# A change to a kernel

A Trainium2 kernel in Tile for eight cores. Each change is traced through the code before it is run; then its result is given, and at the end why.

## The inputs

From the reference program:

~~~python
kernel_name = 'mk_adaln_d2_jaxref_r4_f7faf7'
~~~

The reference program's inputs, by name, type and shape, before any split over the cores:

~~~text
L0_attn_x: bfloat16 [8, 512, 256]
L0_attn_Wqkv: bfloat16 [768, 256]
L0_attn_Wproj: bfloat16 [256, 256]
L0_attn_bproj: bfloat16 [256]
L0_ffn_centroids: bfloat16 [8, 256]
L0_ffn_ln_g: bfloat16 [8, 256]
L0_ffn_ln_b: bfloat16 [8, 256]
L0_ffn_w1: bfloat16 [8, 1024, 256]
L0_ffn_b1: bfloat16 [8, 1024]
L0_ffn_w2: bfloat16 [8, 256, 1024]
L0_ffn_b2: bfloat16 [8, 256]
L0_c: bfloat16 [8, 256]
L0_wmod: bfloat16 [256, 1536]
L1_attn_Wq: bfloat16 [256, 256]
L1_attn_Wk: bfloat16 [256, 256]
L1_attn_Wv: bfloat16 [256, 256]
L1_attn_Wfc: bfloat16 [256, 256]
L1_ffn_Wg: bfloat16 [256, 8]
L1_ffn_W1: bfloat16 [8, 256, 512]
L1_ffn_W2: bfloat16 [8, 512, 256]
L1_c: bfloat16 [8, 256]
L1_wmod: bfloat16 [256, 1536]
~~~

## The kernel

This version passes the check below. Parts that the changes do not touch are left out, as marked.

~~~python
from contextlib import ExitStack
import concourse.bass as bass
import concourse.tile as tile
from concourse import mybir
from concourse.libnrt import PhysicalAddress, get_dma_mask_from_physical, logical_to_physical_core_id
F32 = mybir.dt.float32
F16 = mybir.dt.float16
BF16 = mybir.dt.bfloat16
I32 = mybir.dt.int32
A = mybir.AluOpType
ACT = mybir.ActivationFunctionType
X = mybir.AxisListType.X
ET = mybir.EngineType
GROUPS = [list(range(8))]
CAP = 96
# ... lines 16 to 19 left out
def input_shard_spec():
    m = ("core_a", "core_b", "hbm")
    return {
        "L0_attn_x": (m, None, None),
        "L0_c": (m, None),
        "L1_c": (m, None),
        "L0_ffn_w1": (m, None, None),
        "L0_ffn_w2": (m, None, None),
        "L0_ffn_ln_b": (m, None),
        "L0_ffn_b1": (m, None),
    }
def kernel(tc, ins, outs):
    with ExitStack() as st:
        st.enter_context(tc.manual_schedule(engines={ET.PE, ET.DVE, ET.Activation, ET.Pool, ET.SP}))
        body(tc, ins, outs, st)
def body(tc, ins, outs, st):
    nc = tc.nc
    V, S, P, G, SP = nc.vector, nc.scalar, nc.tensor, nc.gpsimd, nc.sync
    out = outs[0][:, :, :]
    ins = {k: v[tuple(slice(None) for _ in v.shape)] for k, v in ins.items()}
    cp = st.enter_context(tc.tile_pool(name="const", bufs=1))
    wk = st.enter_context(tc.tile_pool(name="work", bufs=2))
    ps = st.enter_context(tc.tile_pool(name="ps", bufs=1, space=bass.MemoryType.PSUM))
    def psum(shape, dt=F32, tag="ps", bufs=6):
        return ps.tile(shape, dt, name="p" + tag, tag=tag, bufs=bufs)
    def ct(name, shape, dt, tag=None):
        return cp.tile(shape, dt, name=name, **({"tag": tag} if tag else {}))
    S.preload_act_table_set("natural_log_exp_and_others")
    csb = ct("csb", [128, 2, 2], BF16)
    x_bf = ct("x_bf", [128, 4, 256], BF16)
    wqkv = ct("wqkv", [128, 6, 256], BF16)
    wmod = [ct("wmod0", [128, 2, 1536], BF16)]
    w1n = ct("w1n", [128, 8, 256], BF16)
    w2n = ct("w2n", [128, 2, 1024], BF16)
    wpr = ct("wpr", [128, 2, 256], BF16)
    bpT = ct("bpT", [128, 2], BF16)
    sm8 = ct("sm8", [8, 3, 256], BF16)
    brow = ct("brow", [10, 128], BF16)
    wg = ct("wg", [128, 2, 8], BF16)
    l1w = ct("l1w", [128, 4, 2, 256], BF16)
    W1 = ct("W1", [128, 8, 2, 512], BF16)
    W2 = ct("W2", [128, 8, 4, 256], BF16)
# ... lines 62 to 94 stand in the diff
    G.affine_select(out=hm0[:], in_=onesh[:].rearrange("p (h m) -> p h m", h=8), pattern=[[-16, 8], [0, 16]], compare_op=A.is_ge, fill=0.0, base=0, channel_multiplier=1)
    G.affine_select(out=hmask[:], in_=hm0[:], pattern=[[16, 8], [0, 16]], compare_op=A.is_ge, fill=0.0, base=15, channel_multiplier=-1)
    G.memset(eps6[:], 1e-6)
    G.affine_select(out=utri[:], in_=onesh[:], pattern=[[1, 128]], compare_op=A.is_gt, fill=0.0, base=0, channel_multiplier=-1)
    v0 = ct("v0", [128, 4, 2, 129], F16)
    G.memset(v0[:, :, :, 128:129], 1.0)
    iotac = ct("iotac", [128, 8, CAP], F16)
    G.iota(iotac[:], pattern=[[128, 8], [1, CAP]], base=0, channel_multiplier=0, allow_small_or_imprecise_dtypes=True)
    iotap = ct("iotap", [128, 8], F32)
    G.iota(iotap[:], pattern=[[128, 8]], base=0, channel_multiplier=1, allow_small_or_imprecise_dtypes=True)
    ebase = ct("ebase", [128, 4, 8], F32)
    G.iota(ebase[:], pattern=[[0, 4], [128, 8]], base=0, channel_multiplier=0, allow_small_or_imprecise_dtypes=True)
    desc = ct("desc", [128, 4, 8], F32)
    G.iota(desc[:], pattern=[[0, 4], [-1, 8]], base=8, channel_multiplier=0, allow_small_or_imprecise_dtypes=True)
    jf = ct("jf", [128, RADIX - 1], F32)
    G.iota(jf[:], pattern=[[1, RADIX - 1]], base=1, channel_multiplier=0, allow_small_or_imprecise_dtypes=True)
    capm = ct("capm", [128, 5], F32)
    G.iota(capm[:], pattern=[[CAP, 5]], base=CAP, channel_multiplier=0, allow_small_or_imprecise_dtypes=True)
    rbase = ct("rbase", [128, 1], F32)
    G.memset(rbase[:], 0.0)
    grid = ct("grid", [128, RADIX - 1], F32)
    gstep = ct("gstep", [128, RADIX - 1], F32)
    gwid = ct("gwid", [128, RADIX - 1], F32)
    for j in range(RADIX - 1):
        G.memset(grid[:, j:j + 1], GRID[j + 1])
        G.memset(gstep[:, j:j + 1], GRID[j + 1] - GRID[j])
        G.memset(gwid[:, j:j + 1], GRID[j + 2] - 2 * GRID[j + 1] + GRID[j])
    def ln_stats(src, mv, i):
        st6 = wk.tile([128, 6], F32, name="st6", bufs=4)
        V.bn_stats(out=st6[:], in_=src)
        V.bn_aggr(out=mv[:, i], in_=st6[:])
    def rstd(mv, r, sl=slice(0, 4)):
        S.activation(out=r[:, sl], in_=mv[:, sl, 1], func=ACT.Ln, bias=epst[:], scale=1.0)
        S.activation(out=r[:, sl], in_=r[:, sl], func=ACT.Exp, scale=-0.5)
    def normalize(dst, src, mv, r, i):
        V.tensor_scalar(out=dst, in0=src, scalar1=mv[:, i, 0:1], scalar2=r[:, i:i + 1], op0=A.subtract, op1=A.mult)
    def mvr(nm):
        return ct("mv" + nm, [128, 4, 2], F32), ct("rs" + nm, [128, 4], F32)
    def mod_evac(hT, pT, mT, jsh, jsc):
        S.activation(out=hT[:, 0, :], in_=pT[0][:], func=ACT.Identity, scale=mT[:, jsc:jsc + 1], bias=mT[:, jsh:jsh + 1])
        V.tensor_scalar(out=hT[:, 1, :], in0=pT[1][:], scalar1=mT[:, jsc + 1:jsc + 2], scalar2=mT[:, jsh + 1:jsh + 2], op0=A.mult, op1=A.add)
    sg = ct("sg", [128, 2, 2], F32)
    cf = ct("cf", [128, 2, 2], F32)
    sc = ct("sc", [128, 2, 2], F16)
    modT = [ct(f"modT{l}", [128, 12], F32) for l in range(2)]
    gat = [ct(f"gat{l}", [128, 12], F32) for l in range(2)]
    def silu(l):
        S.activation(out=sg[:, l], in_=csb[:, l], func=ACT.Exp, scale=-1.0)
        V.tensor_scalar(out=sg[:, l], in0=sg[:, l], scalar1=1.0, scalar2=None, op0=A.add)
        V.reciprocal(out=sg[:, l], in_=sg[:, l])
        V.tensor_copy(out=cf[:, l], in_=csb[:, l])
        V.tensor_mul(out=sc[:, l], in0=sg[:, l], in1=cf[:, l])
    def mods_pe(l):
        pt = psum([128, 12])
        for j in range(12):
            for k in range(2):
                P.matmul(pt[:, j:j + 1], lhsT=wmod[l][:, k, j * 128:(j + 1) * 128], rhs=sc[:, l, k:k + 1], start=(k == 0), stop=(k == 1))
        return pt
    def mods_dve(l, pt):
        mT = modT[l]
        V.tensor_copy(out=mT[:], in_=pt[:])
        V.tensor_scalar(out=mT[:, 2:4], in0=mT[:, 2:4], scalar1=1.0, scalar2=None, op0=A.add)
        V.tensor_scalar(out=mT[:, 8:10], in0=mT[:, 8:10], scalar1=1.0, scalar2=None, op0=A.add)
    def gates_dve(l):
        g = gat[l]
        sgn = wk.tile([128, 12], F32, name="sgn")
        V.tensor_scalar(out=sgn[:], in0=modT[l][:], scalar1=0.0, scalar2=2.0, op0=A.is_ge, op1=A.mult)
        V.scalar_tensor_tensor(out=g[:], in0=sgn[:], scalar=-1.0, in1=modT[l][:], op0=A.add, op1=A.mult)
        V.tensor_scalar(out=g[:], in0=g[:], scalar1=0.25, scalar2=None, op0=A.max)
        V.scalar_tensor_tensor(out=g[:], in0=sgn[:], scalar=-1.0, in1=g[:], op0=A.add, op1=A.mult)
    def row_bcast(cols):
        pb = psum([128, 128 * len(cols)])
        for j, c in enumerate(cols):
            d = wk.tile([128, 128], F16, name="rbc", bufs=4)
# ... lines 169 to 186 stand in the diff
    pT = [psum([128, 512], F16) for k in range(2)]
# ... lines 188 to 200 stand in the diff
            P.transpose(pt[:, a * 128:(a + 1) * 128], w1n[:, a, k * 128:(k + 1) * 128], idb[:])
        return pt
    def w2_tr(hf):
        pt = psum([128, 1024], BF16)
        for j in range(8):
# ... lines 206 to 211 stand in the diff
        e = wk.tile([128, 512], F16, name="phie", bufs=3)
# ... lines 213 to 298 stand in the diff
    for i2 in range(2):
        py = psum([128, 2, 256])
        for ii in range(2):
            i = i2 * 2 + ii
            for k in range(2):
                P.matmul(py[:, ii], lhsT=oT[:, k, i * 128:(i + 1) * 128], rhs=wprT[:, k], start=(k == 0), stop=False, skip_group_check=True)
            for k in range(2):
                P.matmul(py[:, ii, k * 128:(k + 1) * 128], lhsT=gabB[:, k], rhs=idh[:], start=False, stop=(k == 1), skip_group_check=True)
# ... lines 307 to 342 stand in the diff
    mod_evac(hT1, pT, modT[0], 6, 8)
    paf = psum([128, 4, 8])
# ... lines 345 to 371 stand in the diff
            P.matmul(pcum[:, i], lhsT=(utri if j == i else onesh)[:], rhs=oh[:, j], start=(j == 0), stop=(j == i))
    for j in range(4):
# ... lines 374 to 404 stand in the diff
    pacc = [psum([128, 2, 256], tag="acc", bufs=2) for _ in range(2)]
    def disp(e):
        px = psum([128, 2, CAP])
        for k in range(2):
            for i in range(4):
                P.matmul(px[:, k], lhsT=nn[:, i, k * 128:(k + 1) * 128], rhs=Pm[:, i, e * CAP:(e + 1) * CAP], start=(i == 0), stop=(i == 3))
        xe = xes[e] = wk.tile([128, 2, CAP], F16, name="xe", bufs=3)
        V.tensor_tensor(out=xe[:], in0=px[:], in1=gT[:, :, e:e + 1].broadcast_to([128, 2, CAP]), op=A.mult)
    def first(e):
        xe = xes[e]
        b1 = b1all[:, e]
        h1s[e] = []
        for f2 in range(2):
            ph = psum([128, 4, CAP])
            for f in range(4):
                fc = f2 * 4 + f
                for k in range(2):
                    P.matmul(ph[:, f], lhsT=w1all[:, e, k * 1024 + fc * 128:k * 1024 + (fc + 1) * 128], rhs=xe[:, k], start=(k == 0), stop=(k == 1))
            h1 = wk.tile([128, 4, CAP], F16, name=f"h1{f2}", bufs=3)
            h1s[e].append(h1)
            for f in range(4):
                fc = f2 * 4 + f
                if f2 == 0:
                    S.activation(out=h1[:, f], in_=ph[:, f], func=ACT.Relu, bias=b1[:, fc:fc + 1], scale=1.0)
                else:
                    V.tensor_scalar(out=h1[:, f], in0=ph[:, f], scalar1=b1[:, fc:fc + 1], scalar2=0.0, op0=A.add, op1=A.max)
    def second(e):
        py = psum([CAP, 256])
# ... lines 433 to 439 stand in the diff
    x2b = ct("x2b", [128, 4, 256], F32, tag="w2n")
    ohT = ct("ohT", [8, 4, 128], F16)
    srow = ct("srow", [128, 512], F16)
    def prep_row():
        prow = psum([128, 512])
        for i in range(4):
            dg = wk.tile([128, 128], F16, name="dg")
            V.tensor_scalar(out=dg[:], in0=idh[:], scalar1=slot[:, i:i + 1], scalar2=None, op0=A.mult)
            P.matmul(prow[:, i * 128:(i + 1) * 128], lhsT=onesh[:], rhs=dg[:], start=True, stop=True)
        S.copy(out=srow[:], in_=prow[:])
    def prep_a():
        poh = psum([8, 4, 128], F16)
        for i in range(4):
            P.transpose(poh[:, i], oh[:, i], idh[:])
        S.copy(out=ohT[:], in_=poh[:])
        prep_row()
    def prep_pt(e):
        V.tensor_scalar(out=PT[:, e], in0=srow[:CAP], scalar1=iotap[:CAP, e:e + 1], scalar2=None, op0=A.is_equal)
    def prep_b(i):
        pb = psum([128, 256])
        P.matmul(pb[:], lhsT=ohT[:, i], rhs=sm8[:, 2], start=True, stop=True)
        t = wk.tile([128, 256], F32, name="tb2")
        V.scalar_tensor_tensor(out=t[:], in0=pb[:], scalar=alpha[:, i:i + 1], in1=h16[:, i], op0=A.mult, op1=A.add)
        G.tensor_mul(out=t[:], in0=t[:], in1=gbB[:])
        G.tensor_add(out=x2b[:, i], in0=t[:], in1=x2[:, i])
    l1T = ct("l1T", [128, 2, 768], BF16, tag="wqkvT")
    wfcs = ct("wfcs", [128, 2, 256], F16, tag="wprs")
    wfcT = ct("wfcT", [128, 2, 256], F16, tag="wprT")
    def l1_mods():
        silu(1)
        pm = mods_pe(1)
        mods_dve(1, pm)
        gates_dve(1)
    def l1_w(k):
        pt = psum([128, 768], BF16)
        for j in range(3):
            for a in range(2):
                P.transpose(pt[:, (2 * j + a) * 128:(2 * j + a + 1) * 128], l1w[:, j, a, k * 128:(k + 1) * 128], idb[:])
        S.copy(out=l1T[:, k, :], in_=pt[:])
    def l1_fc():
        for a in range(2):
            V.tensor_scalar(out=wfcs[:, a], in0=l1w[:, 3, a], scalar1=gat[1][:, 4 + a:5 + a], scalar2=None, op0=A.mult)
        pt = psum([128, 2, 256], F16)
        for k in range(2):
            for a in range(2):
                P.transpose(pt[:, k, a * 128:(a + 1) * 128], wfcs[:, a, k * 128:(k + 1) * 128], idh[:])
        S.copy(out=wfcT[:], in_=pt[:])
    gb1B = ct("gb1B", [128, 256], F16)
    def l1_gb():
        pgb = row_bcast([gat[1][:, 10:11], gat[1][:, 11:12]])
# ... lines 490 to 502 stand in the diff
        if 1 <= s <= 8:
# ... lines 504 to 516 stand in the diff
            V.tensor_scalar(out=rbase[:], in0=rbase[:], scalar1=float(CAP), scalar2=None, op0=A.add)
            V.tensor_scalar(out=sl3[:], in0=posn[:, 0:4], scalar1=rbase[:], scalar2=None, op0=A.subtract)
            ng_ = wk.tile(b48, F32, name="faw")
            V.tensor_scalar(out=ng_[:], in0=sl3[:], scalar1=0.0, scalar2=1e4, op0=A.is_lt, op1=A.mult)
            V.tensor_add(out=sl3[:], in0=sl3[:], in1=ng_[:])
            V.scalar_tensor_tensor(out=sl3[:], in0=sl3[:], scalar=float(CAP), in1=ebase[:], op0=A.min, op1=A.add)
# ... lines 523 to 541 stand in the diff
    yraw = l1b[:, 8192:16384].bitcast(F16).rearrange("p (e i d) -> p e i d", e=8, i=4)
    vals = ct("vals", [128, 32], F32)
    thr = ct("thr", [128, 8], F32)
    cc = st.enter_context(tc.collective(replica_groups=GROUPS, shared_outs=[vals[:], thr[:], every], sems=4, stream="l1"))
    rstd(mv, rs)
    n16 = ct("n16c", [128, 4, 256], F16, tag="n16")
    pT = [psum([128, 512], F16) for k in range(2)]
    for i in range(4):
        normalize(n16[:, i], x3[:, i], mv, rs, i)
        for k in range(2):
            P.transpose(pT[k][:, i * 128:(i + 1) * 128], n16[:, i, k * 128:(k + 1) * 128], idh[:])
    hT2 = ct("hT2", [128, 2, 512], F16, tag="hT")
    mod_evac(hT2, pT, modT[1], 0, 2)
    prb = ct("prb", [128, 4, 16, 16, 16], F16, tag="w1all")
    qks, vps, psss, exs = {}, {}, {}, {}
    x4 = ct("x4", [128, 4, 256], F32, tag="x2")
    mv, rs = mvr("4")
    n16d = ct("n16d", [128, 4, 256], F16, tag="phik")
    hT3 = ct("hT3", [128, 2, 512], F16, tag="oT")
    plg = psum(b48, tag="acc", bufs=2)
    def at_a(i):
        pqk = psum([128, 512])
        pv = psum([128, 256])
        for k in range(2):
            P.matmul(pqk[:], lhsT=hT2[:, k, i * 128:(i + 1) * 128], rhs=l1T[:, k, 0:512], start=(k == 0), stop=(k == 1))
        for k in range(2):
            P.matmul(pv[:], lhsT=hT2[:, k, i * 128:(i + 1) * 128], rhs=l1T[:, k, 512:768], start=(k == 0), stop=(k == 1))
        qks[i] = wk.tile([128, 512], F16, name="qk", bufs=4)
        S.copy(out=qks[i][:], in_=pqk[:])
        vps[i] = wk.tile([128, 16, 16], F16, name="vp", bufs=4)
        S.copy(out=vps[i][:].rearrange("p d t -> p t d"), in_=pv[:].rearrange("p (t d) -> p t d", t=16))
    NH = 13
    def product(dst, a4, b4):
        G.tensor_mul(out=dst[:, NH:], in0=a4[:, NH:], in1=b4[:, NH:])
        V.tensor_mul(out=dst[:, :NH], in0=a4[:, :NH], in1=b4[:, :NH])
# ... lines 577 to 580 left out
    def at_c(i):
        psss[i] = psum([128, 16, 16])
        for d in range(16):
            P.matmul(psss[i][:], lhsT=idh[:], rhs=prb[:, 2 * (i % 2), :, :, d], start=(d == 0), stop=(d == 15), skip_group_check=True)
    def at_d1(i):
        ng = wk.tile([128, 16], BF16, name="ng")
        with nc.allow_low_precision(reason="softmax shift"):
            V.tensor_reduce(out=ng[:], in_=psss[i][:], axis=X, op=A.max, negate=True)
        P.matmul(psss[i][:], lhsT=idh[:], rhs=ng[:].unsqueeze(2).broadcast_to([128, 16, 16]), start=False, stop=True, skip_group_check=True)
        ex = exs[i] = wk.tile([128, 16, 16], F16, name="ex")
        S.activation(out=ex[:], in_=psss[i][:], func=ACT.Exp, scale=0.25)
    def at_d2(i):
        ex = exs[i]
        zs = wk.tile([128, 16], F32, name="zs")
        zr = wk.tile([128, 16], F32, name="zr")
        V.tensor_reduce(out=zs[:], in_=ex[:], axis=X, op=A.add)
        V.reciprocal(out=zr[:], in_=zs[:])
        V.tensor_tensor(out=ex[:], in0=ex[:], in1=zr[:].unsqueeze(2).broadcast_to([128, 16, 16]), op=A.mult)
# ... lines 599 to 601 left out
    def at_f(i):
        poT = psum([128, 2, 128])
        for hh in range(2):
            for t in range(16):
                P.matmul(poT[:, hh], lhsT=prb[:, 2 * (i % 2) + 1, hh * 8:(hh + 1) * 8, :, t], rhs=idh[:], start=(t == 0), stop=(t == 15))
        oT1 = wk.tile([128, 2, 128], F16, name="oT1")
        S.copy(out=oT1[:], in_=poT[:])
        py = psum([128, 256])
# ... lines 610 to 612 left out
    def at_g(i, py):
        V.tensor_add(out=x4[:, i], in0=py[:], in1=x3[:, i])
        ln_stats(x4[:, i], mv, i)
        rstd(mv, rs, slice(i, i + 1))
        normalize(n16d[:, i], x4[:, i], mv, rs, i)
    def at_h(i):
        pt = psum([128, 2, 128], F16)
        for k in range(2):
            P.transpose(pt[:, k], n16d[:, i, k * 128:(k + 1) * 128], idh[:])
        for k in range(2):
            S.activation(out=hT3[:, k, i * 128:(i + 1) * 128], in_=pt[:, k], func=ACT.Identity,
                         scale=modT[1][:, 8 + k:9 + k], bias=modT[1][:, 6 + k:7 + k])
# ... lines 625 to 664 left out
    V.tensor_reduce(out=lm[:], in_=plg[:], axis=X, op=A.max)
    L = ct("L", b48, F32)
    V.tensor_tensor(out=L[:], in0=plg[:], in1=bc8(lm[:]), op=A.subtract)
    pe_ = ct("pe_", b48, F32)
    S.activation(out=pe_[:], in_=L[:], func=ACT.Exp)
    lz = ct("lz", [128, 4], F32)
    V.tensor_reduce(out=lz[:], in_=pe_[:], axis=X, op=A.add)
    S.activation(out=lz[:], in_=lz[:], func=ACT.Ln)
    V.tensor_tensor(out=L[:], in0=L[:], in1=bc8(lz[:]), op=A.subtract)
    V.tensor_scalar(out=L[:], in0=L[:], scalar1=-103.9, scalar2=None, op0=A.max)
    Ls = ct("Ls", [128, 8, 4], F32)
    V.tensor_copy(out=Ls[:], in_=L[:].rearrange("p i e -> p e i"))
    S.activation(out=pe_[:], in_=L[:], func=ACT.Exp)
    S.preload_act_table_set("gelu_and_others")
    i1 = cc.remote_dma_broadcast_einops(vals[:], Ls[:].rearrange("p e i -> p (e i)"), remote_sem=cc.sems[0], rearrange="R p (S i) -> S p (R i)")
    cc.wait_inc(cc.sems[0], i1, acquire=[vals[:]])
    fin = ct("fin", [128, 4, 256], BF16, tag="x_bf")
    gate = ct("gate", b48, F32)
# ... lines 683 to 688 left out
    def mm1(e):
        for fc in range(4):
            ph = psum([128, 512])
            for k in range(2):
                P.matmul(ph[:], lhsT=W1[:, e, k, fc * 128:(fc + 1) * 128], rhs=hT3[:, k], start=(k == 0), stop=(k == 1))
            S.activation(out=g1b[:, e % 2, fc], in_=ph[:], func=ACT.Gelu)
    def mm2(e):
        res = []
        for i2 in range(2):
            py = psum([128, 2, 256])
            for ii in range(2):
                i = i2 * 2 + ii
                for fc in range(4):
                    P.matmul(py[:, ii], lhsT=g1b[:, e % 2, fc, i * 128:(i + 1) * 128], rhs=W2[:, e, fc], start=(fc == 0), stop=(fc == 3))
            res.append(py)
        return res
    def raw(e, py):
        V.tensor_copy(out=yraw[:, e, 0:2], in_=py[0][:])
        S.copy(out=yraw[:, e, 2:4], in_=py[1][:])
    def accum(e, i2):
        for i in (2 * i2, 2 * i2 + 1):
            d = wk.tile([128, 128], F16, name="dgt_", bufs=6)
            V.tensor_scalar(out=d[:], in0=idh[:], scalar1=gate[:, i, e:e + 1], scalar2=None, op0=A.mult)
            P.matmul(pfin[i2][:, i % 2], lhsT=d[:], rhs=yraw[:, e, i], start=(e == 0 and i % 2 == 0), stop=(e == 7 and i % 2 == 1), skip_group_check=True)
    def round_a(r):
# ... lines 714 to 716 left out
        else:
            cand = wk.tile([128, nj], F32, name="cand")
            V.tensor_scalar(out=cand[:], in0=jw[:, r], scalar1=lo[:], scalar2=None, op0=A.add)
        cmp = wk.tile([128, nj, 32], F16, name="cmp")
        V.tensor_tensor(out=cmp[:], in0=vals[:].unsqueeze(1).broadcast_to([128, nj, 32]), in1=cand[:].unsqueeze(2).broadcast_to([128, nj, 32]), op=A.is_ge)
        cn = wk.tile([128, nj], F16, name="cn")
        with nc.allow_low_precision(reason="counts up to 32 are exact"):
            V.tensor_reduce(out=cn[:], in_=cmp[:], axis=X, op=A.add)
# ... lines 725 to 746 left out
        V.tensor_tensor(out=seli[:], in0=L[:], in1=thr[:].unsqueeze(1).broadcast_to(b48), op=A.is_ge)
        Bv = ct("Bv", b48, F32)
        V.memset(Bv[:], -1e30)
        V.copy_predicated(out=Bv[:], mask=seli[:], data=L[:])
        am = ct("am", [128, 4], F32)
        V.tensor_reduce(out=am[:], in_=Bv[:], axis=X, op=A.max)
        noti = ct("noti", b48, I32)
        V.tensor_scalar(out=noti[:], in0=bc8(am[:]), scalar1=-1e29, scalar2=None, op0=A.is_lt)
        V.copy_predicated(out=Bv[:], mask=noti[:], data=L[:])
        bm = ct("bm", [128, 4], F32)
        V.tensor_reduce(out=bm[:], in_=Bv[:], axis=X, op=A.max)
        oh1 = ct("oh1", b48, F32)
        first_argmax(oh1[:], Bv[:], bm[:])
        V.tensor_mul(out=gate[:], in0=oh1[:], in1=pe_[:])
# ... lines 761 to 779 left out
    V.tensor_copy(out=lof[:], in_=lo[:])
    i1 = cc.remote_dma_broadcast_einops(thr[:], lof[:], remote_sem=cc.sems[1], repeat="R p f -> S p (R f)")
    cc.wait_inc(cc.sems[1], i1, acquire=[thr[:]])
# ... lines 783 to 791 left out
        for i2 in range(2):
            accum(e, i2)
    raw(6, mm2(6))
    for i2 in range(2):
        accum(5, i2)
    p7 = mm2(7)
    V.tensor_copy(out=yraw[:, 7, 0:2], in_=p7[0][:])
    S.copy(out=yraw[:, 7, 2:4], in_=p7[1][:])
    for i2 in range(2):
        accum(6, i2)
    ov = out.rearrange("r (p i) d -> p r (i d)", i=4)
    for i2 in range(2):
        accum(7, i2)
        V.tensor_add(out=fin[:, 2 * i2:2 * i2 + 2], in0=pfin[i2][:], in1=x4[:, 2 * i2:2 * i2 + 2])
        half = slice(512 * i2, 512 * i2 + 512)
        fh = fin[:, 2 * i2:2 * i2 + 2].rearrange("p i d -> p (i d)")
        for arm in tc.SwitchCoreId([ET.Pool], n=128):
# ... lines 809 to 813 left out
            if rank == 0:
                cc.wait_inc(cc.sems[2 + i2], sum(m.bit_count() for m in masks[1:]), acquire=[every[:, 1:8, half]])
            else:
                cc.remote_dma(every[:, rank, half], fh, remote_sem=cc.sems[2 + i2], pid=to.pnc, routing_id=to.rid, dma_engine_mask=masks[rank])
        SP.dma_start(out=ov[:, 0, half], in_=fh)
        SP.dma_start(out=ov[:, 1:8, half], in_=every[:, 1:8, half])
~~~

## The check

Each version is built for the chip and then run in the instruction-level simulator with its race detector on. The run must end, and the outputs must be finite and agree with the reference within bounds. A version can fail by a data race, a semaphore race, a deadlock, NaN or inf, wrong values, a read of memory that it has not written, or a refusal by the build. The simulator fills memory that was never written with NaN and refuses most reads of bytes that still belong to an earlier tile. Tile gives a tile its slot at its first write; tiles of one tag take their slots in the order in which the code first writes them, while other ready work may be reordered; a deadlock over slots is found when the kernel is built. The race detector takes semaphore waits and drains, with what follows from them, as order. Queue order serves between TensorE's matmuls and transposes, except in the row-tile case below; on another engine it does not order a compute instruction's write after an earlier compute instruction's read, whatever the distance. It also counts as data races, when nothing orders them, two engines on one PSUM bank and 32-partition quadrant, reads included; two matmuls from different row tiles of one tiling mode into one bank and quadrant; and two Pool instructions in which different Q7 cores both read or both write the same 16 partitions, the cores being counted from each operand's start partition. A wait on an engine's compute instruction covers its earlier compute instructions. Most reads of SBUF or PSUM bytes last written under another tensor's name are refused, padding included.

## Change 1, to the kernel above

~~~diff
--- before.py
+++ after.py
@@ -62,33 +62,34 @@
     SP.dma_start(out=x_bf[:], in_=ins["L0_attn_x"].rearrange("o (p i) d -> p (o i) d", i=4))
     with nc.allow_non_contiguous_dma(reason="tiny"):
         S.dma_start(out=csb[:, 0, :], in_=ins["L0_c"].rearrange("o (k p) -> p (o k)", p=128))
+    SP.dma_start(out=wqkv[:], in_=ins["L0_attn_Wqkv"].rearrange("(a p) c -> p a c", p=128))
     S.dma_start(out=wmod[0][:], in_=ins["L0_wmod"].rearrange("(k p) n -> p k n", p=128))
-    SP.dma_start(out=wqkv[:], in_=ins["L0_attn_Wqkv"].rearrange("(a p) c -> p a c", p=128))
     SP.dma_start(out=w1n[:], in_=ins["L0_ffn_w1"].rearrange("o (a p) d -> p (o a) d", p=128))
-    SP.dma_start(out=w2n[:], in_=ins["L0_ffn_w2"].rearrange("o (a p) f -> p (o a) f", p=128))
     SP.dma_start(out=brow[0:8, :], in_=ins["L0_ffn_b1"].rearrange("o (f p) -> (o f) p", p=128))
     SP.dma_start(out=brow[8:10, :], in_=ins["L0_ffn_ln_b"].rearrange("o (f p) -> (o f) p", p=128))
-    S.dma_start(out=wpr[:], in_=ins["L0_attn_Wproj"].rearrange("(a p) c -> p a c", p=128))
+    SP.dma_start(out=w2n[:], in_=ins["L0_ffn_w2"].rearrange("o (a p) f -> p (o a) f", p=128))
+    SP.dma_start(out=wpr[:], in_=ins["L0_attn_Wproj"].rearrange("(a p) c -> p a c", p=128))
     with nc.allow_non_contiguous_dma(reason="tiny"):
         SP.dma_start(out=bpT[:], in_=ins["L0_attn_bproj"].rearrange("(k p) -> p k", p=128))
-        SP.dma_start(out=csb[:, 1, :], in_=ins["L1_c"].rearrange("o (k p) -> p (o k)", p=128))
     SP.dma_start(out=sm8[:, 0], in_=ins["L0_ffn_centroids"])
     SP.dma_start(out=sm8[:, 1], in_=ins["L0_ffn_ln_g"])
     SP.dma_start(out=sm8[:, 2], in_=ins["L0_ffn_b2"])
+    with nc.allow_non_contiguous_dma(reason="tiny"):
+        SP.dma_start(out=csb[:, 1, :], in_=ins["L1_c"].rearrange("o (k p) -> p (o k)", p=128))
     SP.dma_start(out=wg[:], in_=ins["L1_ffn_Wg"].rearrange("(k p) e -> p k e", p=128))
     for j, nm in enumerate(["Wq", "Wk", "Wv", "Wfc"]):
         SP.dma_start(out=l1w[:, j], in_=ins["L1_attn_" + nm].rearrange("(a p) c -> p a c", p=128))
-    SP.dma_start(out=W1[:], in_=ins["L1_ffn_W1"].rearrange("e (k p) f -> p e k f", p=128))
-    SP.dma_start(out=W2[:], in_=ins["L1_ffn_W2"].rearrange("e (k p) d -> p e k d", p=128))
     onesh = ct("onesh", [128, 128], F16)
     idh = ct("idh", [128, 128], F16)
+    junk = ct("junk", [128, 512], F16)
     idb = ct("idb", [128, 128], BF16)
     utri = ct("utri", [128, 128], F16)
     hmask = ct("hmask", [128, 8, 16], F16)
     epst = ct("epst", [128, 1], F32)
     eps6 = ct("eps6", [128, 1], F32)
+    G.memset(onesh[:], 1.0)
+    G.memset(junk[:], 0.0)
     G.memset(epst[:], 1e-5)
-    G.memset(onesh[:], 1.0)
     G.affine_select(out=idh[:], in_=onesh[:], pattern=[[-1, 128]], compare_op=A.is_equal, fill=0.0, base=0, channel_multiplier=1)
     G.affine_select(out=idb[:], in_=onesh[:], pattern=[[-1, 128]], compare_op=A.is_equal, fill=0.0, base=0, channel_multiplier=1)
     hm0 = ct("hm0", [128, 8, 16], F16)
@@ -169,18 +170,30 @@
             V.tensor_scalar(out=d[:], in0=onesh[:], scalar1=c, scalar2=None, op0=A.mult)
             P.matmul(pb[:, j * 128:(j + 1) * 128], lhsT=d[:], rhs=idh[:], start=True, stop=True)
         return pb
+    def warm(n):
+        pj = psum([128, 512])
+        for _ in range(n):
+            P.matmul(pj[:, 0:256], lhsT=junk[:, 0:128], rhs=junk[:, 0:256], start=True, stop=True)
+    wqkvT = ct("wqkvT", [128, 2, 768], BF16)
+    w1own = ct("w1own", [128, 2064], BF16)
+    w2own = ct("w2own", [128, 8, 256], BF16)
+    w1all = ct("w1all", [128, 8, 2064], BF16)
+    w2all = ct("w2all", [128, 8, 2048], BF16)
+    n16 = ct("n16", [128, 4, 256], F16)
     mv, rs = mvr("0")
-    for i in range(4):
-        ln_stats(x_bf[:, i], mv, i)
-    rstd(mv, rs)
-    silu(0)
-    pmod = mods_pe(0)
-    wqkvT = ct("wqkvT", [128, 2, 768], BF16)
+    warm(14)
     pts = [psum([128, 768], BF16) for k in range(2)]
     for k in range(2):
         for a in (2, 3, 4, 5, 0, 1):
             P.transpose(pts[k][:, a * 128:(a + 1) * 128], wqkv[:, a, k * 128:(k + 1) * 128], idb[:])
-    n16 = ct("n16", [128, 4, 256], F16)
+    ln_stats(x_bf[:, 0], mv, 0)
+    silu(0)
+    for i in range(1, 4):
+        ln_stats(x_bf[:, i], mv, i)
+    S.copy(out=wqkvT[:, 0], in_=pts[0][:])
+    rstd(mv, rs)
+    S.copy(out=wqkvT[:, 1], in_=pts[1][:])
+    pmod = mods_pe(0)
     for i in range(4):
         normalize(n16[:, i], x_bf[:, i], mv, rs, i)
     mods_dve(0, pmod)
@@ -188,13 +201,8 @@
     for i in range(4):
         for k in range(2):
             P.transpose(pT[k][:, i * 128:(i + 1) * 128], n16[:, i, k * 128:(k + 1) * 128], idh[:])
-    S.copy(out=wqkvT[:, 0], in_=pts[0][:])
-    S.copy(out=wqkvT[:, 1], in_=pts[1][:])
     hT = ct("hT", [128, 2, 512], F16)
     mod_evac(hT, pT, modT[0], 0, 2)
-    w1own = ct("w1own", [128, 2064], BF16)
-    w2own = ct("w2own", [128, 8, 256], BF16)
-    pw = []
     def w1_tr(k):
         pt = psum([128, 1024], BF16)
         for a in range(8):
@@ -206,6 +214,24 @@
             f, a = 4 * hf + j // 2, j % 2
             P.transpose(pt[:, j * 128:(j + 1) * 128], w2n[:, a, f * 128:(f + 1) * 128], idb[:])
         return pt
+    pw1 = [w1_tr(0), w1_tr(1)]
+    V.tensor_copy(out=w1own[:, 0:1024], in_=pw1[0][:])
+    S.copy(out=w1own[:, 1024:2048], in_=pw1[1][:])
+    pbr = psum([128, 10], BF16)
+    P.transpose(pbr[:], brow[:], idb[:10, :10])
+    bcol = ct("bcol", [128, 10], BF16)
+    V.tensor_copy(out=bcol[:], in_=pbr[:])
+    cb32 = ct("cb32", [128, 8], F32)
+    def bias_pe():
+        pcv = psum([128, 8])
+        for f in range(8):
+            for k in range(2):
+                P.matmul(pcv[:, f:f + 1], lhsT=w1own[:, k * 1024 + f * 128:k * 1024 + (f + 1) * 128], rhs=bcol[:, 8 + k:9 + k], start=(k == 0), stop=(k == 1))
+        V.tensor_add(out=cb32[:], in0=pcv[:], in1=bcol[:, 0:8])
+        V.tensor_copy(out=w1own[:, 2048:2056].bitcast(F16), in_=cb32[:])
+        V.tensor_sub(out=w1own[:, 2056:2064].bitcast(F16), in0=cb32[:], in1=w1own[:, 2048:2056].bitcast(F16))
+    cw = tc.collective(replica_groups=GROUPS, shared_outs=[w1all[:], w2all[:]], sems=2, stream="w")
+    cc = cw.__enter__()
     phik = ct("phik", [128, 4, 256], F16)
     phiqT = ct("phiqT", [128, 2, 512], F16)
     def phi(dst, src, w):
@@ -213,86 +239,85 @@
         S.activation(out=e[:, :w], in_=src, func=ACT.Relu, scale=-1.0)
         S.activation(out=e[:, :w], in_=e[:, :w], func=ACT.Exp, scale=-1.0)
         V.scalar_tensor_tensor(out=dst, in0=src, scalar=0.0, in1=e[:, :w], op0=A.max, op1=A.add)
-    pks = []
-    for i in range(4):
+    def kv_proj(i):
         pk = psum([128, 512])
         for k in range(2):
             P.matmul(pk[:], lhsT=hT[:, k, i * 128:(i + 1) * 128], rhs=wqkvT[:, k, 256:768], start=(k == 0), stop=(k == 1))
         V.tensor_copy(out=v0[:, i, :, 0:128], in_=pk[:, 256:512].rearrange("p (a b) -> p a b", a=2))
         phi(phik[:, i], pk[:, 0:256], 256)
-    pq = [psum([128, 512]) for hh in range(2)]
+    def q_proj(hh):
+        pq = psum([128, 512])
+        for k in range(2):
+            P.matmul(pq[:], lhsT=wqkvT[:, k, hh * 128:(hh + 1) * 128], rhs=hT[:, k, :], start=(k == 0), stop=(k == 1))
+        phi(phiqT[:, hh], pq[:], 512)
+    kv_proj(0)
+    kv_proj(1)
+    bias_pe()
+    i1 = cc.remote_dma_broadcast_einops(w1all[:], w1own[:], remote_sem=cc.sems[0], repeat="R p f -> S p R f")
+    pw2 = w2_tr(0)
+    V.tensor_copy(out=w2own[:, 0:4, :].rearrange("p a b -> p (a b)"), in_=pw2[:])
+    kv_proj(2)
+    kv_proj(3)
+    pw2 = w2_tr(1)
+    V.tensor_copy(out=w2own[:, 4:8, :].rearrange("p a b -> p (a b)"), in_=pw2[:])
+    i2 = cc.remote_dma_broadcast_einops(w2all[:], w2own[:].rearrange("p a b -> p (a b)"), remote_sem=cc.sems[1], repeat="R p f -> S p R f")
+    q_proj(0)
+    q_proj(1)
+    gates_dve(0)
+    wprs = ct("wprs", [128, 2, 256], F16)
+    for a in range(2):
+        V.tensor_scalar(out=wprs[:, a], in0=wpr[:, a], scalar1=gat[0][:, 4 + a:5 + a], scalar2=None, op0=A.mult)
+    gab = ct("gab", [128, 2], F32)
+    V.tensor_mul(out=gab[:], in0=gat[0][:, 4:6], in1=bpT[:])
+    gabB = ct("gabB", [128, 2, 128], F16)
+    for k in range(2):
+        V.tensor_scalar(out=gabB[:, k], in0=onesh[:], scalar1=gab[:, k:k + 1], scalar2=None, op0=A.mult)
+    pkv = [psum([128, 129]) for hh in range(2)]
     for hh in range(2):
-        for k in range(2):
-            P.matmul(pq[hh][:], lhsT=wqkvT[:, k, hh * 128:(hh + 1) * 128], rhs=hT[:, k, :], start=(k == 0), stop=(k == 1))
-    pw1 = w1_tr(0)
-    phi(phiqT[:, 0], pq[0][:], 512)
-    V.tensor_copy(out=w1own[:, 0:1024], in_=pw1[:])
-    pw1 = w1_tr(1)
-    phi(phiqT[:, 1], pq[1][:], 512)
-    V.tensor_copy(out=w1own[:, 1024:2048], in_=pw1[:])
-    pbr = psum([128, 10], BF16)
-    P.transpose(pbr[:], brow[:], idb[:10, :10])
-    bcol = ct("bcol", [128, 10], BF16)
-    V.tensor_copy(out=bcol[:], in_=pbr[:])
-    pcv = psum([128, 8])
-    for f in range(8):
-        for k in range(2):
-            P.matmul(pcv[:, f:f + 1], lhsT=w1own[:, k * 1024 + f * 128:k * 1024 + (f + 1) * 128], rhs=bcol[:, 8 + k:9 + k], start=(k == 0), stop=(k == 1))
-    cb32 = ct("cb32", [128, 8], F32)
-    V.tensor_add(out=cb32[:], in0=pcv[:], in1=bcol[:, 0:8])
-    V.tensor_copy(out=w1own[:, 2048:2056].bitcast(F16), in_=cb32[:])
-    V.tensor_sub(out=w1own[:, 2056:2064].bitcast(F16), in0=cb32[:], in1=w1own[:, 2048:2056].bitcast(F16))
-    w1all = ct("w1all", [128, 8, 2064], BF16)
-    w2all = ct("w2all", [128, 8, 2048], BF16)
-    with tc.collective(replica_groups=GROUPS, shared_outs=[w1all[:], w2all[:]], sems=2, stream="w") as cc:
-        i1 = cc.remote_dma_broadcast_einops(w1all[:], w1own[:], remote_sem=cc.sems[0], repeat="R p f -> S p R f")
-        pkv = [psum([128, 129]) for hh in range(2)]
-        for hh in range(2):
-            for i in range(4):
-                P.matmul(pkv[hh][:], lhsT=phik[:, i, hh * 128:(hh + 1) * 128], rhs=v0[:, i, hh, :], start=(i == 0), stop=(i == 3))
-        kvb = [wk.tile([128, 128], F16, name="kvb") for hh in range(2)]
-        ksb = [wk.tile([128, 128], F16, name="ksb") for hh in range(2)]
-        hm = hmask[:].rearrange("p a b -> p (a b)")
-        for hh in range(2):
-            ks1 = wk.tile([128, 1], F32, name="ks1")
-            V.tensor_copy(out=ks1[:], in_=pkv[hh][:, 128:129])
-            V.tensor_scalar(out=ksb[hh][:], in0=hm, scalar1=ks1[:], scalar2=None, op0=A.mult)
-            V.tensor_mul(out=kvb[hh][:], in0=pkv[hh][:, 0:128], in1=hm)
-        pn, po = [], []
-        for hh in range(2):
-            pn.append(psum([128, 512]))
-            po.append(psum([128, 512]))
-            P.matmul(pn[hh][:], lhsT=ksb[hh][:], rhs=phiqT[:, hh], start=True, stop=True)
-            P.matmul(po[hh][:], lhsT=kvb[hh][:], rhs=phiqT[:, hh], start=True, stop=True)
-        rnt = ct("rnt", [128, 2, 512], F32, tag="x2")
-        rn = [rnt[:, hh] for hh in range(2)]
-        for hh in range(2):
-            S.activation(out=rn[hh], in_=pn[hh][:], func=ACT.Ln, bias=eps6[:], scale=1.0)
-            S.activation(out=rn[hh], in_=rn[hh], func=ACT.Exp, scale=-1.0)
-        gates_dve(0)
-        wprs = ct("wprs", [128, 2, 256], F16)
+        for i in range(4):
+            P.matmul(pkv[hh][:], lhsT=phik[:, i, hh * 128:(hh + 1) * 128], rhs=v0[:, i, hh, :], start=(i == 0), stop=(i == 3))
+    ptw = psum([128, 2, 256], F16)
+    for k in range(2):
         for a in range(2):
-            V.tensor_scalar(out=wprs[:, a], in0=wpr[:, a], scalar1=gat[0][:, 4 + a:5 + a], scalar2=None, op0=A.mult)
-        gab = ct("gab", [128, 2], F32)
-        V.tensor_mul(out=gab[:], in0=gat[0][:, 4:6], in1=bpT[:])
-        gabB = ct("gabB", [128, 2, 128], F16)
-        for k in range(2):
-            V.tensor_scalar(out=gabB[:, k], in0=onesh[:], scalar1=gab[:, k:k + 1], scalar2=None, op0=A.mult)
-        ptw = psum([128, 2, 256], F16)
-        for k in range(2):
-            for a in range(2):
-                P.transpose(ptw[:, k, a * 128:(a + 1) * 128], wprs[:, a, k * 128:(k + 1) * 128], idh[:])
-        wprT = ct("wprT", [128, 2, 256], F16)
-        V.tensor_copy(out=wprT[:], in_=ptw[:])
-        oT = ct("oT", [128, 2, 512], F16)
-        for hh in range(2):
-            V.tensor_mul(out=oT[:, hh], in0=po[hh][:], in1=rn[hh])
-        pw2 = [w2_tr(0), w2_tr(1)]
-        S.copy(out=w2own[:, 0:4, :].rearrange("p a b -> p (a b)"), in_=pw2[0][:])
-        S.copy(out=w2own[:, 4:8, :].rearrange("p a b -> p (a b)"), in_=pw2[1][:])
-        i2 = cc.remote_dma_broadcast_einops(w2all[:], w2own[:].rearrange("p a b -> p (a b)"), remote_sem=cc.sems[1], repeat="R p f -> S p R f")
-        cc.wait_inc(cc.sems[0], i1, acquire=[w1all[:]])
-        cc.wait_inc(cc.sems[1], i2, acquire=[w2all[:]])
+            P.transpose(ptw[:, k, a * 128:(a + 1) * 128], wprs[:, a, k * 128:(k + 1) * 128], idh[:])
+    kvb = [wk.tile([128, 128], F16, name="kvb") for hh in range(2)]
+    ksb = [wk.tile([128, 128], F16, name="ksb") for hh in range(2)]
+    hm = hmask[:].rearrange("p a b -> p (a b)")
+    pn, po = [], []
+    rnt = ct("rnt", [128, 2, 512], F32, tag="x2")
+    rn = [rnt[:, hh] for hh in range(2)]
+    for hh in range(2):
+        V.tensor_scalar(out=ksb[hh][:], in0=hm, scalar1=pkv[hh][:, 128:129], scalar2=None, op0=A.mult)
+        V.tensor_mul(out=kvb[hh][:], in0=pkv[hh][:, 0:128], in1=hm)
+    wprT = ct("wprT", [128, 2, 256], F16)
+    V.tensor_copy(out=wprT[:], in_=ptw[:])
+    for hh in range(2):
+        pn.append(psum([128, 512]))
+        po.append(psum([128, 512]))
+        P.matmul(pn[hh][:], lhsT=ksb[hh][:], rhs=phiqT[:, hh], start=True, stop=True)
+        P.matmul(po[hh][:], lhsT=kvb[hh][:], rhs=phiqT[:, hh], start=True, stop=True)
+    for hh in range(2):
+        S.activation(out=rn[hh], in_=pn[hh][:], func=ACT.Ln, bias=eps6[:], scale=1.0)
+        S.activation(out=rn[hh], in_=rn[hh], func=ACT.Exp, scale=-1.0)
+    oT = ct("oT", [128, 2, 512], F16)
+    for hh in range(2):
+        V.tensor_mul(out=oT[:, hh], in0=po[hh][:], in1=rn[hh])
+    cc.wait_inc(cc.sems[0], i1, acquire=[w1all[:]])
+    cc.wait_inc(cc.sems[1], i2, acquire=[w2all[:]])
+    cw.__exit__(None, None, None)
+    pt = psum([128, 4, 8], BF16)
+    for k in range(2):
+        for j in range(2):
+            P.transpose(pt[:, 2 * j + k], sm8[:, j, k * 128:(k + 1) * 128], idb[:8, :8])
+    smT = ct("smT", [128, 4, 8], F32)
+    centT = ct("centT", [128, 2, 8], BF16)
+    S.copy(out=centT[:], in_=pt[:, 0:2])
+    S.copy(out=smT[:], in_=pt[:])
+    gT = smT[:, 2:4]
+    wmod.append(ct("wmod1", [128, 2, 1536], BF16, tag="wmod0"))
+    S.dma_start(out=wmod[1][:], in_=ins["L1_wmod"].rearrange("(k p) n -> p k n", p=128))
+    S.dma_start(out=W1[:], in_=ins["L1_ffn_W1"].rearrange("e (k p) f -> p e k f", p=128))
+    S.dma_start(out=W2[:], in_=ins["L1_ffn_W2"].rearrange("e (k p) d -> p e k d", p=128))
     x2 = ct("x2", [128, 4, 256], F32, tag="x2")
     mv, rs = mvr("1")
     pys = []
@@ -307,36 +332,11 @@
         V.tensor_add(out=x2[:, 2 * i2:2 * i2 + 2], in0=py[:], in1=x_bf[:, 2 * i2:2 * i2 + 2])
         for ii in range(2):
             ln_stats(x2[:, i2 * 2 + ii], mv, i2 * 2 + ii)
+    n16 = ct("n16b", [128, 4, 256], F16, tag="n16")
+    pT = [psum([128, 512], F16) for k in range(2)]
     rstd(mv, rs)
-    scB = ct("scB", [128, 2, 128], F16)
-    for k in range(2):
-        V.tensor_scalar(out=scB[:, k], in0=onesh[:], scalar1=sg[:, 0, k:k + 1], scalar2=cf[:, 0, k:k + 1], op0=A.mult, op1=A.mult)
-    psc = psum([128, 512])
-    for k in range(2):
-        P.matmul(psc[:], lhsT=scB[:, k], rhs=wmod[0][:, k, 768:1280], start=(k == 0), stop=(k == 1))
-    shB = ct("shB", [128, 256], F16)
-    cbB = ct("cbB", [128, 256], F16)
-    S.copy(out=shB[:], in_=psc[:, 0:256])
-    S.activation(out=cbB[:], in_=psc[:, 256:512], func=ACT.Identity, bias=1.0)
-    wmod.append(ct("wmod1", [128, 2, 1536], BF16, tag="wmod0"))
-    SP.dma_start(out=wmod[1][:], in_=ins["L1_wmod"].rearrange("(k p) n -> p k n", p=128))
-    pgb = row_bcast([gat[0][:, 10:11], gat[0][:, 11:12]])
-    gbB = ct("gbB", [128, 256], F32)
-    S.copy(out=gbB[:], in_=pgb[:])
-    pt = psum([128, 4, 8], BF16)
-    for k in range(2):
-        for j in range(2):
-            P.transpose(pt[:, 2 * j + k], sm8[:, j, k * 128:(k + 1) * 128], idb[:8, :8])
-    smT = ct("smT", [128, 4, 8], F32)
-    centT = ct("centT", [128, 2, 8], BF16)
-    S.copy(out=centT[:], in_=pt[:, 0:2])
-    S.copy(out=smT[:], in_=pt[:])
-    gT = smT[:, 2:4]
-    n16 = ct("n16b", [128, 4, 256], F16, tag="n16")
     for i in range(4):
         normalize(n16[:, i], x2[:, i], mv, rs, i)
-    pT = [psum([128, 512], F16) for k in range(2)]
-    for i in range(4):
         for k in range(2):
             P.transpose(pT[k][:, i * 128:(i + 1) * 128], n16[:, i, k * 128:(k + 1) * 128], idh[:])
     hT1 = ct("hT1", [128, 2, 512], F16, tag="hT")
@@ -345,27 +345,33 @@
     for i in range(4):
         for k in range(2):
             P.matmul(paf[:, i], lhsT=hT1[:, k, i * 128:(i + 1) * 128], rhs=centT[:, k], start=(k == 0), stop=(k == 1))
+    ph16 = psum([128, 4, 256], F16)
+    for i in range(4):
+        for k in range(2):
+            P.transpose(ph16[:, i, k * 128:(k + 1) * 128], hT1[:, k, i * 128:(i + 1) * 128], idh[:])
     h16 = ct("h16", [128, 4, 256], F16, tag="phik")
     mv2, rs2 = mvr("2")
-    for i in range(4):
-        V.tensor_mul(out=h16[:, i], in0=n16[:, i], in1=cbB[:])
-        V.tensor_add(out=h16[:, i], in0=h16[:, i], in1=shB[:])
     b48 = [128, 4, 8]
     def bc8(t):
         return t.unsqueeze(2).broadcast_to(b48)
-    aff = ct("aff", b48, F32)
-    V.tensor_copy(out=aff[:], in_=paf[:])
-    mx = ct("mx", [128, 4], F32)
-    V.tensor_reduce(out=mx[:], in_=aff[:], axis=X, op=A.max)
-    def first_argmax(oh, val, mxt):
+    def first_argmax(oh, val, mxt, between=()):
+        between = list(between) + [None] * 3
         w_ = wk.tile(b48, F32, name="faw")
         m_ = wk.tile([128, 4], F32, name="fam")
         V.tensor_tensor(out=w_[:], in0=val, in1=bc8(mxt), op=A.is_equal)
+        if between[0]:
+            between[0]()
         V.tensor_mul(out=w_[:], in0=w_[:], in1=desc[:])
+        if between[1]:
+            between[1]()
         V.tensor_reduce(out=m_[:], in_=w_[:], axis=X, op=A.max)
+        if between[2]:
+            between[2]()
         V.tensor_tensor(out=oh, in0=w_[:], in1=bc8(m_[:]), op=A.is_equal)
+    mx = ct("mx", [128, 4], F32)
+    V.tensor_reduce(out=mx[:], in_=paf[:], axis=X, op=A.max)
     oh = ct("oh", b48, F16)
-    first_argmax(oh[:], aff[:], mx[:])
+    first_argmax(oh[:], paf[:], mx[:], [lambda i=i: ln_stats(ph16[:, i], mv2, i) for i in range(3)])
     pcum = psum([128, 5, 8])
     for i in range(4):
         for j in range(i + 1):
@@ -374,31 +380,41 @@
         P.matmul(pcum[:, 4], lhsT=onesh[:], rhs=oh[:, j], start=(j == 0), stop=(j == 3))
     alpha = ct("alpha", [128, 4], F32)
     S.activation(out=alpha[:], in_=mx[:], func=ACT.Exp, scale=-1.0)
-    for i in range(4):
-        ln_stats(h16[:, i], mv2, i)
+    ln_stats(ph16[:, 3], mv2, 3)
     rstd(mv2, rs2)
     sl3 = ct("sl3", b48, F32)
     slot = ct("slot", [128, 4], F32)
     V.scalar_tensor_tensor(out=sl3[:], in0=pcum[:, 0:4], scalar=float(CAP), in1=ebase[:], op0=A.min, op1=A.add)
     V.tensor_mul(out=sl3[:], in0=sl3[:], in1=oh[:])
+    nn = ct("nn", [128, 4, 256], F16, tag="phiqT")
+    normalize(nn[:, 0], ph16[:, 0], mv2, rs2, 0)
     V.tensor_reduce(out=slot[:], in_=sl3[:], axis=X, op=A.add)
     Pm = ct("Pm", [128, 4, 8 * CAP], F16)
-    nn = ct("nn", [128, 4, 256], F16, tag="phiqT")
+    normalize(nn[:, 1], ph16[:, 1], mv2, rs2, 1)
+    def place(i):
+        V.tensor_scalar(out=Pm[:, i], in0=iotac[:].rearrange("p a b -> p (a b)"), scalar1=slot[:, i:i + 1], scalar2=None, op0=A.is_equal)
     for i in range(4):
-        V.tensor_scalar(out=Pm[:, i], in0=iotac[:].rearrange("p a b -> p (a b)"), scalar1=slot[:, i:i + 1], scalar2=None, op0=A.is_equal)
-        normalize(nn[:, i], h16[:, i], mv2, rs2, i)
+        place(i)
+        if i >= 2:
+            normalize(nn[:, i], ph16[:, i], mv2, rs2, i)
+    S.copy(out=h16[:], in_=ph16[:])
     V.tensor_scalar(out=alpha[:], in0=alpha[:], scalar1=1.0, scalar2=None, op0=A.add)
     V.reciprocal(out=alpha[:], in_=alpha[:])
+    gbB = ct("gbB", [128, 256], F32)
+    def l0_gb():
+        pgb = row_bcast([gat[0][:, 10:11], gat[0][:, 11:12]])
+        S.copy(out=gbB[:], in_=pgb[:])
     posn = ct("posn", [128, 5, 8], F32)
-    V.tensor_copy(out=posn[:], in_=pcum[:])
-    cmax = ct("cmax", [128, 1], F32)
-    V.tensor_reduce(out=cmax[:], in_=posn[:, 4], axis=X, op=A.max)
-    over = ct("over", [128, 5], F32)
-    V.tensor_scalar(out=over[:], in0=capm[:], scalar1=cmax[:], scalar2=None, op0=A.is_lt)
-    nrf = ct("nrf", [128, 1], F32)
-    V.tensor_reduce(out=nrf[:], in_=over[:], axis=X, op=A.add)
     nri = ct("nri", [128, 1], I32)
-    V.tensor_copy(out=nri[:], in_=nrf[:])
+    def rounds():
+        V.tensor_copy(out=posn[:], in_=pcum[:])
+        cmax = ct("cmax", [128, 1], F32)
+        V.tensor_reduce(out=cmax[:], in_=posn[:, 4], axis=X, op=A.max)
+        over = ct("over", [128, 5], F32)
+        V.tensor_scalar(out=over[:], in0=capm[:], scalar1=cmax[:], scalar2=None, op0=A.is_lt)
+        nrf = ct("nrf", [128, 1], F32)
+        V.tensor_reduce(out=nrf[:], in_=over[:], axis=X, op=A.add)
+        V.tensor_copy(out=nri[:], in_=nrf[:])
     xes, h1s = {}, {}
     ye = ct("ye", [CAP, 8, 256], F16, tag="w1n")
     PT = ct("PT", [CAP, 8, 512], F16)
@@ -433,7 +449,7 @@
         for fc in range(8):
             P.matmul(py[:], lhsT=h1s[e][fc // 4][:, fc % 4], rhs=w2all[:, e, fc * 256:(fc + 1) * 256], start=(fc == 0), stop=(fc == 7))
         V.tensor_mul(out=ye[:, e], in0=py[:], in1=gbB[:CAP])
-    def comb(e):
+    def comb(e, pacc):
         for i in range(4):
             P.matmul(pacc[i // 2][:, i % 2], lhsT=PT[:, e, i * 128:(i + 1) * 128], rhs=ye[:, e],
                      start=(e == 0 and i % 2 == 0), stop=(e == 7 and i % 2 == 1), skip_group_check=True)
@@ -490,13 +506,13 @@
         S.copy(out=gb1B[:], in_=pgb[:])
     def w2_gb(e):
         V.tensor_mul(out=W2[:, e], in0=W2[:, e], in1=gb1B[:].unsqueeze(1).broadcast_to([128, 4, 256]))
-    extra = {0: [prep_a], 1: [lambda: [prep_pt(e) for e in range(4)]], 2: [lambda: [prep_pt(e) for e in range(4, 8)], lambda: prep_b(0), l1_mods],
+    b1all = ct("b1all", [128, 8, 8], F32)
+    extra = {0: [rounds, prep_a], 1: [l0_gb, lambda: [prep_pt(e) for e in range(4)]], 2: [lambda: [prep_pt(e) for e in range(4, 8)], lambda: prep_b(0), l1_mods],
              3: [lambda: prep_b(1), l1_gb], 4: [lambda: prep_b(2), lambda: l1_w(0)], 5: [lambda: prep_b(3), lambda: l1_w(1)], 6: [l1_fc, lambda: w2_gb(0), lambda: w2_gb(1)],
              7: [lambda: w2_gb(2), lambda: w2_gb(3)], 8: [lambda: w2_gb(4), lambda: w2_gb(5)], 9: [lambda: w2_gb(6), lambda: w2_gb(7)]}
-    b1all = ct("b1all", [128, 8, 8], F32)
     disp(0)
+    V.tensor_add(out=b1all[:], in0=w1all[:, :, 2048:2056].bitcast(F16), in1=w1all[:, :, 2056:2064].bitcast(F16))
     disp(1)
-    V.tensor_add(out=b1all[:], in0=w1all[:, :, 2048:2056].bitcast(F16), in1=w1all[:, :, 2056:2064].bitcast(F16))
     for s in range(10):
         if s < 8:
             first(s)
@@ -504,13 +520,10 @@
             second(s - 1)
         if s + 2 < 8:
             disp(s + 2)
+        if s >= 2:
+            comb(s - 2, pacc)
         for f in extra.get(s, []):
             f()
-        if s >= 2:
-            comb(s - 2)
-    x3 = ct("x3", [128, 4, 256], F32, tag="w2own")
-    for i in range(4):
-        V.scalar_tensor_tensor(out=x3[:, i], in0=pacc[i // 2][:, i % 2], scalar=alpha[:, i:i + 1], in1=x2b[:, i], op0=A.mult, op1=A.add)
     nr = nc.values_load(nri[0:1, 0:1], min_val=0, max_val=5)
     with tc.If(nr > 0):
         with tc.For_i(0, nr, 1):
@@ -523,19 +536,21 @@
             V.tensor_mul(out=sl3[:], in0=sl3[:], in1=oh[:])
             V.tensor_reduce(out=slot[:], in_=sl3[:], axis=X, op=A.add)
             for i in range(4):
-                V.tensor_scalar(out=Pm[:, i], in0=iotac[:].rearrange("p a b -> p (a b)"), scalar1=slot[:, i:i + 1], scalar2=None, op0=A.is_equal)
+                place(i)
             prep_row()
-            pacc = [psum([128, 2, 256], tag="acc", bufs=2) for _ in range(2)]
+            more = [psum([128, 2, 256]) for _ in range(2)]
             for e in range(8):
                 prep_pt(e)
                 disp(e)
                 first(e)
                 second(e)
-                comb(e)
+                comb(e, more)
             for i in range(4):
-                V.scalar_tensor_tensor(out=x3[:, i], in0=pacc[i // 2][:, i % 2], scalar=alpha[:, i:i + 1], in1=x3[:, i], op0=A.mult, op1=A.add)
+                V.scalar_tensor_tensor(out=x2b[:, i], in0=more[i // 2][:, i % 2], scalar=alpha[:, i:i + 1], in1=x2b[:, i], op0=A.mult, op1=A.add)
+    x3 = ct("x3", [128, 4, 256], F32, tag="w2own")
     mv, rs = mvr("3")
     for i in range(4):
+        V.scalar_tensor_tensor(out=x3[:, i], in0=pacc[i // 2][:, i % 2], scalar=alpha[:, i:i + 1], in1=x2b[:, i], op0=A.mult, op1=A.add)
         ln_stats(x3[:, i], mv, i)
     l1b = w2all[:].rearrange("p e f -> p (e f)")
     every = l1b[:, 0:8192].rearrange("p (r f) -> p r f", r=8)
~~~

### Trace

**Step 1. The diff in order.**
- Load hunk: DMA queues and order change. W1 and W2 loads leave the top. `junk` [128,512] F16 (1024 bytes) is added. `onesh` and `junk` memsets go first.
- Prologue hunk: `warm(14)` writes a "ps" tile. `wqkv` transposes, stats, `silu(0)`, the `wqkvT` copies and `mods_pe(0)` are reordered.
- Attention hunks: `pw1`, `pbr` and the definition of `bias_pe` move ahead of `kv_proj`/`q_proj`; `bias_pe()` is called between `kv_proj(1)` and `kv_proj(2)`. The collective is opened by `cw.__enter__()` and closed by `cw.__exit__`. `ks1` is removed. `scalar1=pkv[hh][:, 128:129]` is used instead.
- After the collective: `smT`/`centT`, then `wmod1`, W1 and W2 loads on the Activation queue.
- FFN head: `scB`, `psc`, `shB`, `cbB`, `aff` and the inline `gbB` fill are removed. `ph16` [128,4,256] F16 is added. `first_argmax` gains `between`. `l0_gb` and `rounds` become functions.
- Expert loop: `comb` takes `pacc`. `extra` becomes `0: [rounds, prep_a], 1: [l0_gb, ...]`. `comb(s - 2, pacc)` moves before the extras.
- Overflow loop: `more` comes from tag "ps". It accumulates into `x2b`, and `x3` is formed afterwards.

**Step 2. `junk` and `warm`.** `G.memset(junk[:], 0.0)` covers all 512 columns, before `warm` in the code. The matmuls read columns 0:256, output [128,256] fp32 = 1024 bytes, within one 2 KiB bank. Nobody reads `pj`, and every writer is TensorE, so a later tile in that slot is written by the same queue first. This is legal.

**Step 3. PSUM slots in the prologue, six of tag "ps".** `pj`, `pts[0]`, `pts[1]`, `pmod`, `pT[0]`, `pT[1]` are six. Does any first write need a slot whose reader comes later? The `pts` readers are the two `S.copy(out=wqkvT...)` lines, before `pmod`. The `pmod` reader `mods_dve(0, pmod)` precedes the `pT` transposes. The next two, `pw1`, follow those readers. No cycle arises.

**Step 4. `wmod`.** The former reader of `wmod[0]` beyond `mods_pe(0)` was `psc`, now removed. `wmod1` takes the tag "wmod0" with its first write in `S.dma_start(out=wmod[1][:]...)`, after `mods_pe(0)`. Its reader `mods_pe(1)` sits in `l1_mods` at s=2. The tile release orders the DMA behind the matmuls.

**Step 5. The weight broadcast.** `w1own` is filled at 0:1024 (Vector), 1024:2048 (Scalar) and 2048:2064 (`bias_pe`). The broadcast `i1` is coded after `bias_pe()`. `w2own` halves 0:4 and 4:8 are both copied before `i2`. Both waits, on `cc.sems[0]` and `cc.sems[1]`, remain before `cw.__exit__`. `b1all` reads `w1all` after them. All sources are complete.

**Step 6. `pkv` as pointer scalar.** `V.tensor_scalar(out=ksb[hh][:], in0=hm, scalar1=pkv[hh][:, 128:129]...)` has one SBUF tensor and a PSUM scalar. The Trainium skill's PSUM page limits Vector instructions to one PSUM tensor input and says pointer scalars do not count. `kvb` has one PSUM input. Then `pkv` and `ptw` are evacuated before the four `pn`/`po` writes; 4 live tiles fit in 6.

**Step 7. `ph16`.** 4*256*2 = 2048 bytes, exactly one bank. The transposes of `hT1[:, k, i*128:...]` return tokens on partitions and features at `k*128`, the former `h16` layout. The former expression was n16 times (1 + columns 1024:1280) plus columns 768:1024; `mod_evac(hT1, pT, modT[0], 6, 8)` uses the same columns. Each [128,128] 2-byte transpose has even runs and a 4-byte start, so elements land in place. Readers are `ln_stats`, `normalize` and `S.copy(out=h16[:]...)`; Vector and Scalar accesses of one tensor's bank are serialized by Tile. `prep_b` reads `h16` later.

**Step 8. `paf` straight from PSUM.** `mx` and the `is_equal` both use the same fp32 words, one PSUM input each. The maximum still matches exactly. The `between` list is padded with three `None`, so indices 0 to 2 exist.

**Step 9. `rounds`.** It reads `pcum` in the extras of s=0. Live "ps" tiles then: `pcum` plus `px(1)`, `ph` twice, `px(2)` at most, five of six. `nri` is written before `nc.values_load(nri...)`.

**Step 10. `gbB`: who writes it before its first read?** The old fill, `S.copy(out=gbB[:], in_=pgb[:])`, stood before the expert loop. Now only `l0_gb` holds that line, and its only printed call is through `extra[1]`. The loop body order is `first(s)`, `second(s - 1)` under `if 1 <= s <= 8`, `disp(s + 2)`, `comb(s - 2, pacc)`, then `for f in extra.get(s, []): f()`.
- s=0: `first(0)`, no `second`, `disp(2)`, then `rounds`, `prep_a`. `gbB` is not written.
- s=1: `first(1)`, then `second(0)`, whose last line is `V.tensor_mul(out=ye[:, e], in0=py[:], in1=gbB[:CAP])`. This reads 96 partitions of `gbB`. `disp(3)` follows, and only then does `l0_gb` run.
- s=2: `second(1)` reads a filled `gbB`.
- s=8: `second(7)` likewise.

Could other bytes stand in for it? `gbB = ct("gbB", [128, 256], F32)` has no shared tag and nothing else names it as an output. Could scheduling move the fill ahead? Dependencies are recorded in code order, so the later write is a write after that read, not its producer. Thus `second(0)` reads a tile with no write behind it. The failure holds on every schedule.

**Step 11. `comb` moved before the extras.** `comb(0)` at s=2 needs `PT[:, 0]`, made in `extra[1]`. `comb(4)` at s=6 needs `PT[:, 4]`, made in `extra[2]`. `ye[:, 0]` is written at s=1. The order serves, apart from the bad `ye[:, 0]`.

**Step 12. Overflow loop.** `pacc` stays in tag "acc" until `x3`, while `more` holds two of the six "ps" slots. `disp`, `first` and `second` need at most four others, each evacuated in turn. `x2b` gains alpha times `more`, and `x3` adds alpha times `pacc`: the same sum. `x3` is first written after the loop, under tag "w2own", whose DMA was waited for.

**Step 13. Weighing.** One fault stands: `second(0)` at s=1 uses `gbB` before `l0_gb` writes it. It is certain and independent of timing. The forecast is a refused read of never-written memory. Were that read let through, the NaN fill would reach `ye[:, 0]`; a builder that stops on a tile with no slot is the other possible form, so the read itself is ranked first.

Verdict before the run: it reads memory that it has not written, or goes out of bounds (chance of passing: 3 in 100).

### Result

The version read memory that it had not written, or went out of bounds.

~~~text
concourse.bass_interp.WorkerFailure: Worker process crashed during simulation: 3 (exit code 1), 4 (exit code 1), 6 (exit code 1), 7 (exit code 1)
Worker 3 raised RuntimeError: Attempt to read data for sbuf tensor gbB_652 (id: 109) accessed memory that's uninitialized
(The other workers' errors are in this exception's `raised`, and on stderr.)
~~~

## Trying a fix

Step 10 found this fault. The refused tensor `gbB_652` is the `gbB` that `second(0)` reads at s=1, before `l0_gb` in `extra[1]` fills it. The fill must come earlier in code; the end of s=0 suffices and keeps it out of the FFN head.

~~~diff
--- before.py
+++ after.py
@@ -508,5 +508,5 @@
         V.tensor_mul(out=W2[:, e], in0=W2[:, e], in1=gb1B[:].unsqueeze(1).broadcast_to([128, 4, 256]))
     b1all = ct("b1all", [128, 8, 8], F32)
-    extra = {0: [rounds, prep_a], 1: [l0_gb, lambda: [prep_pt(e) for e in range(4)]], 2: [lambda: [prep_pt(e) for e in range(4, 8)], lambda: prep_b(0), l1_mods],
+    extra = {0: [rounds, prep_a, l0_gb], 1: [lambda: [prep_pt(e) for e in range(4)]], 2: [lambda: [prep_pt(e) for e in range(4, 8)], lambda: prep_b(0), l1_mods],
              3: [lambda: prep_b(1), l1_gb], 4: [lambda: prep_b(2), lambda: l1_w(0)], 5: [lambda: prep_b(3), lambda: l1_w(1)], 6: [l1_fc, lambda: w2_gb(0), lambda: w2_gb(1)],
              7: [lambda: w2_gb(2), lambda: w2_gb(3)], 8: [lambda: w2_gb(4), lambda: w2_gb(5)], 9: [lambda: w2_gb(6), lambda: w2_gb(7)]}
~~~

`l0_gb` now runs in the extras of s=0, so its `S.copy` covers all of `gbB` before `second(0)` and every later reader. Its one "ps" tile comes after `rounds` has read `pcum` and `prep_a` has evacuated `poh` and `prow`, so every earlier tile in that tag already has its readers in code and no slot cycle arises. The remaining risk is a second fault further on, which the early stop hid. Chance of passing: 86 in 100.

The patched version passed the check.

The run confirms that `gbB` is filled before every read that the simulator makes, and that the stop hid no second fault that this check reports on its inputs; the patched version was not run on a chip. The patch cures the fault. It gives up only the place of `l0_gb` among the extras of s=1, and the fill stays out of the FFN head. By the code, a call directly after `disp(1)` would serve too. No run tested the change's other hunks alone.

## Why change 1 failed

Dependencies follow the order in which the code writes its instructions: a fill written after a read is ordered behind that read and cannot feed it. The rule comes from how Tile records accesses. Before the change, the inline fill ahead of the expert loop protected `second(0)`.

A chip would be harmed too: by the code, `ye[:, 0]` would be `py` multiplied by whatever bytes lie in `gbB`, and `comb(0, pacc)` adds that into the result. Not run on a chip.

The trace in hindsight. The forecast was right, and by the real cause: step 10 decided it by running s=0, s=1 and s=2 through the loop body.

Step 9 rightly leaves `px(0)` out of its list, although `disp(0)` precedes the loop: the `ph` matmuls of `first(0)` read `xes[0]`, so `px(0)` has been evacuated before the first `ph` is written.

The passing run of the patched version shows that the remaining hunks together, such as the `ph16`, `pkv` and `warm` changes, satisfy the simulator; it settles nothing about a chip. Step 13's alternative, a builder stop, did not occur.

To carry over. When an inline fill becomes a deferred function called from a per-iteration list, run the first iterations in body order and check that the call precedes the first reader, also within one iteration.
